# A change to a kernel

A Trainium2 kernel in Tile for eight cores. Each change is traced through the code before it is run; then its result is given, and at the end why.

## The inputs

From the reference program:

~~~python
kernel_name = 'mk_adj_preln_d2_adj_r2_bf4812'
~~~

The reference program's inputs, by name, type and shape, before any split over the cores:

~~~text
x: bfloat16 [8192, 128]
adj: bfloat16 [8192, 8192]
L0_gnn_h: bfloat16 [8192, 128]
L1_gnn_W_msg: bfloat16 [128, 128]
L1_gnn_b_msg: bfloat16 [128]
L1_gnn_W_ih: bfloat16 [384, 128]
L1_gnn_W_hh: bfloat16 [384, 128]
L1_gnn_b_ih: bfloat16 [384]
L1_gnn_b_hh: bfloat16 [384]
~~~

## The kernel

This version passes the check below.

~~~python
import random
from collections import Counter
from concourse import mybir
from concourse.replica_groups import get_cc_xor_peer_info
BF = mybir.dt.bfloat16
F32 = mybir.dt.float32
ACT = mybir.ActivationFunctionType
ALU = mybir.AluOpType
ENG = mybir.EngineType
CORES = ("core_a", "core_b", "hbm")
def input_shard_spec():
    return {"adj": (CORES, None), "x": (CORES, None), "L0_gnn_h": (CORES, None)}
def kernel(tc, ins, outs):
    nc = tc.nc
    adj, x, h = ins["adj"], ins["x"], ins["L0_gnn_h"]
    out = outs[0]
    def rows(ap):
        return ap.rearrange("(p t) f -> p (t f)", t=8)
    adj_v = adj.rearrange("(m b e) (R q k) -> b R e q m k", m=128, b=4, e=2, R=8, q=4)
    out_v = out.rearrange("(R p t) f -> p R (t f)", R=8, p=128, t=8)
    with (
        tc.sbuf_pool(name="big", bufs=1) as big,
        tc.sbuf_pool(name="land", bufs=6) as land,
        tc.sbuf_pool(name="const", bufs=1) as cp,
        tc.sbuf_pool(name="work", bufs=2) as wp,
        tc.sbuf_pool(name="gates", bufs=2) as gp,
        tc.psum_pool(name="psl1", bufs=1) as psl1,
        tc.psum_pool(name="psl0", bufs=2) as psl0,
        tc.psum_pool(name="psg", bufs=1) as psg,
        tc.psum_pool(name="pst", bufs=2) as pst,
    ):
        T = [big.tile([128, 32, 256], F32, name=f"T{b}") for b in range(4)]
        H0 = [big.tile([128, 8, 256], BF, name=f"H0_{k}") for k in range(4)]
        M1 = [big.tile([128, 8, 128], BF, name=f"M1_{t}") for t in range(8)]
        WHOLE = slice(0, 128)
        CUTS = [(WHOLE,), (slice(0, 64), slice(64, 128)), (slice(0, 96), slice(96, 128))]
        CUTS += [(slice(0, 64), slice(64, 96), slice(96, 128))]
        Y = [H0[b] for b in range(4)]
        xo = cp.tile([128, 8, 128], BF, name="xo")
        x_rows = rows(x)
        for k in range(2):
            nc.sync.dma_start(
                out=xo[:, 4 * k : 4 * k + 4, :].rearrange("p t f -> p (t f)"), in_=x_rows[:, 512 * k : 512 * k + 512]
            )
        ho = cp.tile([128, 8, 128], BF, name="ho")
        h0 = cp.tile([128, 8, 128], BF, name="h0")
        eps = cp.tile([128, 1], F32, name="eps")
        warm = cp.tile([128, 1], F32, name="warm")
        def stats(src, n, tag):
            st = wp.tile([128, n, 6], F32, name=f"st{tag}")
            mv = wp.tile([128, n, 2], F32, name=f"mv{tag}")
            for t in range(n):
                nc.vector.bn_stats(out=st[:, t, :], in_=src[:, t, :])
            for t in range(n):
                nc.vector.bn_aggr(out=mv[:, t, :], in_=st[:, t, :])
            return mv
        with (
            tc.collective(
                replica_groups=[list(range(8))], shared_outs=[t[:] for t in H0 + M1], sems=17
            ) as cc,
            tc.manual_schedule(engines={ENG.PE, ENG.DVE, ENG.Activation, ENG.Pool, ENG.SP}),
        ):
            def gather(k, dst, src):
                n = cc.remote_dma_broadcast_einops(dst, src, remote_sem=cc.sems[k], repeat="R p c -> S p R c")
                cc.wait_inc(cc.sems[k], n, acquire=[dst])
            def to_rank0(parts):
                count = Counter(k for k, *_ in parts)
                for arm in tc.SwitchCoreId([ENG.Pool, ENG.SP]):
                    me = arm.logical % 8
                    masks = [
                        get_cc_xor_peer_info(arm.logical - me + r, r, node_id_4=arm.node_id_4).peer_dma_mask
                        for r in range(8)
                    ]
                    peer = get_cc_xor_peer_info(arm.logical, me, node_id_4=arm.node_id_4)
                    waiting = []
                    for k, dst, ps, src, store in parts:
                        cc.remote_dma(
                            dst[ps, me, :], src, remote_sem=cc.sems[k], pid=peer.peer_pid,
                            routing_id=peer.peer_routing_id, dma_engine_mask=peer.peer_dma_mask,
                        )
                        waiting.append((dst[ps], store))
                        if me == 0 and len(waiting) == count[k]:
                            n = sum(bin(m).count("1") for m in masks) * count[k]
                            cc.wait_inc(cc.sems[k], n, acquire=[arrived for arrived, _ in waiting])
                            for arrived, store in waiting:
                                nc.sync.dma_start(out=store, in_=arrived)
                        if len(waiting) == count[k]:
                            waiting = []
            def load(k):
                t, R = divmod(k, 8)
                b, e = divmod(t, 2)
                A = land.tile([128, 4, 256], BF, name="A")
                nc.sync.dma_start(out=A[:], in_=adj_v[b, R, e])
                nc.vector.transpose(
                    out=T[b][:, 4 * R : 4 * R + 4, 128 * e : 128 * e + 128].rearrange("p c (r s) -> p s c r", s=4),
                    in_=A[:].rearrange("p s k -> p (s k)").bitcast(F32).rearrange("p (s r c) -> p s c r", s=4, c=4),
                )
            nc.vector.memset(eps[:], 1e-5)
            nc.vector.memset(warm[:], 1.0)
            nc.scalar.activation(warm[:], warm[:], ACT.Sqrt)
            def ln0_stats(k):
                mv = stats(xo[:, 2 * k : 2 * k + 2, :], 2, f"a{k}")
                sd = wp.tile([128, 2], F32, name=f"sd{k}")
                nc.scalar.activation(sd[:], mv[:, :, 1], ACT.Sqrt, bias=eps[:])
                return mv, sd
            def ln0_apply(k, mv, sd):
                rs = wp.tile([128, 2], F32, name=f"rs{k}")
                nc.vector.reciprocal(out=rs[:], in_=sd[:])
                hk = h0[:, 2 * k : 2 * k + 2, :]
                if k % 2 == 0:
                    for t in range(2):
                        nc.vector.tensor_scalar(
                            out=hk[:, t, :], in0=xo[:, 2 * k + t, :], scalar1=mv[:, t, 0:1], scalar2=rs[:, t : t + 1],
                            op0=ALU.subtract, op1=ALU.mult,
                        )
                    nc.vector.tensor_scalar_max(out=hk, in0=hk, scalar1=0.0)
                else:
                    nn = wp.tile([128, 2], F32, name=f"nn{k}")
                    nc.vector.scalar_tensor_tensor(
                        out=nn[:], in0=mv[:, :, 0], scalar=-1.0, in1=rs[:], op0=ALU.mult, op1=ALU.mult
                    )
                    for t in range(2):
                        nc.scalar.activation(
                            hk[:, t, :], xo[:, 2 * k + t, :], ACT.Relu, bias=nn[:, t : t + 1], scale=rs[:, t : t + 1]
                        )
                gather(k, H0[k][:], hk.rearrange("p t f -> p (t f)"))
            s0, s1 = ln0_stats(0), ln0_stats(1)
            ln0_apply(0, *s0)
            s2 = ln0_stats(2)
            ln0_apply(1, *s1)
            s3 = ln0_stats(3)
            ln0_apply(2, *s2)
            ln0_apply(3, *s3)
            nc.scalar.activation(warm[:], warm[:], ACT.Sigmoid)
            wn = cp.tile([128, 8, 128], BF, name="wn")
            wt = cp.tile([128, 8, 128], BF, name="wt")
            bias = cp.tile([128, 4], F32, name="bias")
            idf = cp.tile([128, 128], F32, name="idf")
            idb = cp.tile([128, 128], BF, name="idb")
            nc.gpsimd.memset(idf[:], 0.0)
            nc.gpsimd.affine_select(
                out=idf[:], in_=idf[:], compare_op=ALU.not_equal, fill=1.0, base=0,
                pattern=[[-1, 128]], channel_multiplier=1,
            )
            nc.gpsimd.memset(wn[:, 7, :], 0.0)
            HO = {8: (0, 256), 18: (256, 512), 37: (512, 1024)}
            def side_loads(k):
                if k == 5:
                    nc.sync.dma_start(out=wn[:, 0, :], in_=ins["L1_gnn_W_msg"][:, :])
                if k in HO:
                    lo, hi = HO[k]
                    nc.sync.dma_start(
                        out=ho[:].rearrange("p t f -> p (t f)")[:, lo:hi], in_=rows(h)[:, lo:hi]
                    )
                if k == 64:
                    for c in range(4):
                        for t, nm in ((1, "L1_gnn_W_ih"), (4, "L1_gnn_W_hh")):
                            nc.sync.dma_start(
                                out=wn[32 * c : 32 * c + 32, t : t + 3, :].rearrange("r t (a s) -> r (t a) s", s=32),
                                in_=ins[nm][:, 32 * c : 32 * c + 32].rearrange("(a r) s -> r a s", r=32),
                            )
                    nc.sync.dma_start(out=wn[0:3, 7, :], in_=ins["L1_gnn_b_ih"].rearrange("(o p) -> o p", o=3))
                    nc.sync.dma_start(out=wn[3:6, 7, :], in_=ins["L1_gnn_b_hh"].rearrange("(o p) -> o p", o=3))
                    nc.sync.dma_start(out=wn[6:7, 7, :], in_=ins["L1_gnn_b_msg"].rearrange("(o p) -> o p", o=1))
            wmT = wt[:, 0, :]
            wihT = [wt[:, 1 + i, :] for i in range(3)]
            whhT = [wt[:, 4 + i, :] for i in range(3)]
            bcol = cp.tile([128, 7], F32, name="bcol")
            b_r, b_z = bias[:, 0:1], bias[:, 1:2]
            b_in, b_hn, b_msg = bcol[:, 2:3], bcol[:, 5:6], bcol[:, 6:7]
            def weight_transposes(ts):
                for t in ts:
                    tp = pst.tile([128, 512], F32, name="tp")
                    tpb = tp[:].bitcast(BF)[:, 0:128]
                    nc.tensor.transpose(tpb, wn[:, t, :], idb[:])
                    if t < 7:
                        nc.scalar.copy(out=wt[:, t, :], in_=tpb)
                    else:
                        nc.scalar.copy(out=bcol[:], in_=tpb[:, 0:7])
                if 7 in ts:
                    nc.gpsimd.tensor_add(out=bias[:, 0:2], in0=bcol[:, 0:2], in1=bcol[:, 3:5])
            base = cp.tile([128, 8, 128], F32, name="base")
            x1 = base
            h1 = cp.tile([128, 8, 128], BF, name="h1")
            h1T = cp.tile([128, 8, 128], BF, name="h1T")
            acc1t = [psl1.tile([128, 512], F32, name=f"acc1_{b}") for b in range(2)]
            acc1 = [acc1t[b % 2][:, (b // 2) * 256 : (b // 2) * 256 + 256] for b in range(4)]
            def adjT(b, R, c, e):
                return T[b][:, 4 * R + c, :].bitcast(BF).rearrange("p (i e)->p i e", e=2)[:, :, e]
            def l0_mm(t, R, acc, js):
                b, e = divmod(t, 2)
                for j in js:
                    nc.tensor.matmul(
                        acc[:, 0:128], lhsT=adjT(b, R, j // 2, j % 2)[:, e * 128 : e * 128 + 128],
                        rhs=H0[j // 2][:, R, (j % 2) * 128 : (j % 2) * 128 + 128],
                        start=(R == 0 and j == 0), stop=(R == 7 and j == 7), skip_group_check=True,
                    )
            mhalf = cp.tile([128, 1], F32, name="mhalf")
            nc.gpsimd.memset(mhalf[:], -0.5)
            EARLY = (0,)
            unscaled, rstd, after_m = {}, {}, {}
            def post(t, acc):
                xt = x1[:, t, :]
                nc.vector.scalar_tensor_tensor(
                    out=xt, in0=acc[:, 0:128], scalar=0.9, in1=xt, op0=ALU.mult, op1=ALU.add
                )
                mv = stats(x1[:, t : t + 1, :], 1, "b")
                if t in EARLY:
                    hu = wp.tile([128, 128], BF, name="hu")
                    nc.vector.tensor_scalar(
                        out=hu[:], in0=xt, scalar1=mv[:, 0, 0:1], scalar2=0.0, op0=ALU.subtract, op1=ALU.max
                    )
                    unscaled[t] = hu
                rp = wp.tile([128, 1], F32, name="rp")
                ve = wp.tile([128, 1], F32, name="ve")
                nc.vector.tensor_scalar_add(out=ve[:], in0=mv[:, 0, 1:2], scalar1=1e-5)
                nc.gpsimd.tensor_tensor(out=rp[:], in0=ve[:], in1=mhalf[:], op=ALU.pow)
                nn = wp.tile([128, 1], F32, name="nn")
                nc.gpsimd.tensor_scalar(
                    out=nn[:], in0=rp[:], scalar1=mv[:, 0, 0:1], scalar2=-1.0, op0=ALU.mult, op1=ALU.mult
                )
                rstd[t] = rp
                later = [lambda: nc.scalar.activation(h1[:, t, :], xt, ACT.Relu, bias=nn[:], scale=rp[:])]
                if t in EARLY:
                    after_m[t] = later[0]
                else:
                    later[0]()
            def h_tr(src, dst):
                tp = pst.tile([128, 512], F32, name="tp")
                tpb = tp[:].bitcast(BF)[:, 0:128]
                nc.tensor.transpose(tpb, src, idb[:])
                nc.scalar.copy(out=dst, in_=tpb)
            def m_tr(t):
                if t in EARLY:
                    huT = wp.tile([128, 128], BF, name="huT")
                    h_tr(unscaled[t][:], huT[:])
                    unscaled[t] = huT
                else:
                    h1_tr(t)
            def h1_tr(t):
                h_tr(h1[:, t, :], h1T[:, t, :])
            def m_mm(t):
                mp = pst.tile([128, 512], F32, name="tp")
                hT = unscaled[t][:] if t in EARLY else h1T[:, t, :]
                nc.tensor.matmul(mp[:, 0:128], lhsT=hT, rhs=wmT, start=True, stop=True)
                m = wp.tile([128, 128], BF, name="m")
                if t in EARLY:
                    nc.scalar.mul(m[:], mp[:, 0:128], rstd[t][:])
                    after_m[t]()
                else:
                    nc.scalar.copy(out=m[:], in_=mp[:, 0:128])
                gather(4 + t, M1[t][:], m[:])
            opened = set()
            def l1_mm(t, b, es, half, ps=slice(0, 128), acc=None, key=None, last=False):
                c, e = divmod(t, 2)
                o = acc1_v[b][:, es, ps] if acc is None else acc
                key = b % 2 if key is None else key
                for R in range(4 * half, 4 * half + 4):
                    nc.tensor.matmul(
                        o, lhsT=M1[t][:, R, :], rhs=adjT(b, R, c, e).rearrange("k (e p) -> k e p", e=2)[:, es, ps],
                        start=(key not in opened), stop=(last and R == 4 * half + 3), skip_group_check=True,
                    )
                    opened.add(key)
            BOTH = slice(0, 2)
            acc1_v = [acc1[b].rearrange("f (e p) -> f e p", e=2) for b in range(4)]
            class Piece:
                def __init__(self, i, b, ps):
                    self.i, self.b, self.ps = i, b, ps
                    self.acc, self.bank = acc1_v[b][:, :, ps], b % 2
                    self.key = self.bank
                    if b == 3:
                        self.bank = i % 2
                        where = acc1[3] if self.bank else acc1[0]
                        self.acc = where[:, 0 : 2 * (ps.stop - ps.start)].rearrange("f (e p) -> f e p", e=2)
                        self.key = self.bank if i == 3 else f"piece {i}"
                    self.n = self.ps.stop - self.ps.start
                    self.hT = h1T[:, 2 * self.b : 2 * self.b + 2, self.ps]
                    self.zh, self.p1 = zhp[i % 2]
                def gate(self, nm, dt=F32):
                    return gp.tile([128, 2, 128], dt, name=nm)[:, :, self.ps]
                def last(self, half):
                    self.fill(7, BOTH, half, half == 1)
                def fill(self, t, es, half, last=False):
                    l1_mm(t, self.b, es, half, self.ps, self.acc[:, es, :], self.key, last)
                def relu(self):
                    self.msg = wp.tile([128, 2, self.n], BF, name=f"msg{self.n}")
                    nc.scalar.activation(self.msg[:], self.acc, ACT.Relu, bias=b_msg)
                def pre(self):
                    pool, names = (psg, ("ga", "gb")) if self.i % 2 == 0 else (psl0, ("acc0", "acc0"))
                    ga, gb = [pool.tile([128, 512], F32, name=nm) for nm in names]
                    n = self.n
                    self.g = g = [
                        gt[:, o : o + 2 * n].rearrange("f (e p) -> f e p", e=2)
                        for gt, o in ((ga, 0), (ga, 2 * n), (gb, 0), (gb, 2 * n))
                    ]
                    for k, first in ((0, True), (1, False), (3, True)):
                        nc.tensor.matmul(
                            g[k], lhsT=whhT[min(k, 2)], rhs=self.hT, start=first, stop=False, skip_group_check=True
                        )
                def gates(self):
                    for k in (0, 2, 1):
                        nc.tensor.matmul(
                            self.g[k], lhsT=wihT[k], rhs=self.msg[:], start=False, stop=True, skip_group_check=True
                        )
                def sig_r(self):
                    self.r = self.gate("gr")
                    nc.scalar.activation(self.r, self.g[0], ACT.Sigmoid, bias=b_r)
                def sig_z(self):
                    self.z = self.gate("gz", BF)
                    nc.scalar.activation(self.z, self.g[1], ACT.Sigmoid, bias=b_z)
                def rh(self):
                    self.n2 = self.gate("gn2")
                    nc.vector.scalar_tensor_tensor(
                        out=self.n2, in0=self.g[3], scalar=b_hn, in1=self.r, op0=ALU.add, op1=ALU.mult
                    )
                def add(self):
                    nc.vector.tensor_add(out=self.n2, in0=self.n2, in1=self.g[2])
                def tanh(self):
                    self.nn = self.gate("gnn", BF)
                    nc.scalar.activation(self.nn, self.n2, ACT.Tanh, bias=b_in)
                def zc(self):
                    self.c = self.gate("gzc", BF)
                    nc.vector.tensor_scalar(
                        out=self.c, in0=self.z, scalar1=-1.0, scalar2=1.0, op0=ALU.mult, op1=ALU.add
                    )
                def zhm(self):
                    nc.vector.tensor_mul(out=self.zh[:, :, self.ps], in0=self.z, in1=self.hT)
                def prod(self):
                    nc.vector.tensor_mul(out=self.p1[:, :, self.ps], in0=self.nn, in1=self.c)
                def total(self):
                    nc.vector.tensor_add(
                        out=self.p1[:, :, self.ps], in0=self.p1[:, :, self.ps], in1=self.zh[:, :, self.ps]
                    )
                def out_zh(self):
                    self.tp = pst.tile([128, 512], F32, name="tp")
                    self.back(self.zh, True, False)
                def out_p(self):
                    self.back(self.p1, False, True)
                def out_total(self):
                    self.tp = pst.tile([128, 512], F32, name="tp")
                    self.back(self.p1, True, True)
                def back(self, src, first, last):
                    for e in range(2):
                        nc.tensor.matmul(
                            self.tp[:, e * 128 : e * 128 + 128], lhsT=src[:, e, :], rhs=idb[:],
                            start=(first and e == 0), stop=last, skip_group_check=True,
                        )
                def send(self):
                    b, ps = self.b, self.ps
                    yb = cp.tile([128, 2, 128], BF, name=f"yb{self.i}")
                    nc.vector.tensor_add(
                        out=yb[ps], in0=self.tp[ps, 0:256].rearrange("p (t f) -> p t f", t=2),
                        in1=x1[ps, 2 * b : 2 * b + 2, :],
                    )
                    to_send.append((
                        12 + max(0, self.i - 1), Y[b], ps, yb[ps].rearrange("p t f -> p (t f)"), out_v[ps, :, 256 * b : 256 * b + 256]
                    ))
            to_send = []
            zhp = [[cp.tile([128, 2, 128], BF, name=f"{nm}{k}") for nm in ("zh", "p1")] for k in range(2)]
            for pair in zhp:
                for z in pair:
                    nc.gpsimd.memset(z[:], 0.0)
            ahead = list(range(64))
            def load_to(k):
                while ahead and ahead[0] <= k:
                    side_loads(ahead[0])
                    load(ahead.pop(0))
                    if not ahead:
                        side_loads(64)
            LEAD = [1, 2, 2, 3, 3, 3, 3, 3]
            UNIT = 0.53
            units = [(t, i, half) for i in range(8) for t in range(7) for half in range(2)]
            now, ready = 12.0, {}
            def arrive(k):
                late = 0.2 * (k >= 18) + 0.4 * (k >= 37) + 0.73 * max(0, (k - 2) // 8 - 1)
                return 24.6 + 0.794 * (k - 7) + late
            def fill_unit():
                for u in units:
                    t, i, half = u
                    if i < 6 and ready.get(t, 1e9) <= now and arrive(8 * i + 4 * half + 3) <= now:
                        units.remove(u)
                        l1_mm(t, i // 2, slice(i % 2, i % 2 + 1), half)
                        return True
                return False
            load_to(2)
            nc.gpsimd.tensor_copy(out=idb[:], in_=idf[:])
            load_to(4)
            accs, pending = {}, []
            def run_pending():
                nonlocal now
                for p in list(pending):
                    if p[0] <= now:
                        pending.remove(p)
                        p[1](*p[2:])
                        now += 0.07
            HEAD = 6
            for t in range(8):
                acc = psl0.tile([128, 512], F32, name="acc0")
                if t == 0:
                    load_to(HEAD)
                    for q in range(4):
                        for R in range(HEAD):
                            l0_mm(0, R, acc, (2 * q, 2 * q + 1))
                            now += 0.14
                    weight_transposes([0])
                    now = max(now, arrive(HEAD))
                for R in range(8):
                    if t == 0 and R < HEAD:
                        continue
                    k = 8 * t + R
                    load_to(k + LEAD[t])
                    while now < arrive(k):
                        run_pending()
                        if fill_unit():
                            now += UNIT / 2
                        else:
                            now += 0.1
                    for j in (0, 4):
                        run_pending()
                        l0_mm(t, R, acc, range(j, j + 4))
                        now += UNIT / 2
                    if R == 5 + 2 * (t == 0):
                        nc.gpsimd.tensor_scalar_mul(out=base[:, t, :], in0=ho[:, t, :], scalar1=0.1)
                        nc.gpsimd.tensor_add(out=base[:, t, :], in0=base[:, t, :], in1=xo[:, t, :])
                post(t, acc)
                start = max(now + 0.2, arrive(min(63, 8 * t + 7 + LEAD[t])))
                if t in EARLY:
                    pending.append((start + 1.3, m_tr, t))
                    pending.append((start + 1.9, m_mm, t))
                    pending.append((start + 3.5, h1_tr, t))
                    ready[t] = start + 5.2
                else:
                    pending.append((start + 2.65, m_tr, t))
                    pending.append((start + 3.3, m_mm, t))
                    ready[t] = start + (7.2 if t < 7 else 6.3)
            weights_at, weights_done = now + 6.0, False
            while now < ready[7]:
                run_pending()
                if not weights_done and weights_at <= now:
                    for t in (1, 4):
                        nc.vector.transpose(
                            out=wt[:, t : t + 3, :].rearrange("p t f -> p (t f)"),
                            in_=wn[:, t : t + 3, :].rearrange("p t f -> p (t f)"),
                        )
                    weight_transposes([7])
                    weights_done = True
                    now += 0.07
                if fill_unit():
                    now += UNIT / 2
                else:
                    now += 0.1
            for p in pending:
                p[1](*p[2:])
            LAT = {
                "PE": {"PE": 0.0, "ACT": 0.2, "DVE": 0.2},
                "ACT": {"PE": 0.175, "ACT": 0.13, "DVE": 0.155},
                "DVE": {"PE": 0.17, "ACT": 0.13, "DVE": 0.13},
            }
            def plan(cut, on_dve):
                pieces = [(b, WHOLE) for b in range(3)] + [(3, ps) for ps in cut]
                ops, done = [], {}
                def op(eng, dur, fn, *deps, bank=None, filler=False, behind=()):
                    ops.append((eng, dur, fn, deps, behind, bank, i, filler))
                    return len(ops) - 1
                for i, (b, ps) in enumerate(pieces):
                    P = Piece(i, b, ps)
                    n = P.n
                    f = n / 128
                    bank = P.bank
                    after = [done[i - 1 - (i > 3), "relu"]] if i > 3 else []
                    fill = []
                    for t in range(7):
                        for half in range(2):
                            es = [slice(e, e + 1) for e in range(2) if (t, 2 * b + e, half) in units]
                            if b == 3:
                                assert len(es) == 2
                                es = [BOTH]
                            for e in es:
                                fill.append(op(
                                    "PE", 0.265 * f * (e.stop - e.start), lambda P=P, args=(t, e, half): P.fill(*args),
                                    *after, bank=bank, filler=True,
                                ))
                    last0 = op("PE", 0.53 * f, lambda P=P: P.last(0), *fill, bank=bank)
                    last1 = op("PE", 0.53 * f, lambda P=P: P.last(1), last0, bank=bank)
                    free = [done[i - 2, "prod"], done[i - 2, "send"]] if i > 1 else []
                    pre = op("PE", 0.4 * f, P.pre, *free)
                    relu = done[i, "relu"] = op("ACT", 0.15 + 0.2 * f, P.relu, last1, *free, bank=bank)
                    gates = op("PE", 0.4 * f, P.gates, relu, pre)
                    r = op("ACT", 0.15 + 0.2 * f, P.sig_r, gates)
                    rh = op("DVE", 0.13 + 0.27 * f, P.rh, r)
                    z = op("ACT", 0.15 + 0.2 * f, P.sig_z, gates, r)
                    add = op("DVE", 0.07 + 0.27 * f, P.add, rh)
                    tanh = op("ACT", 0.19 + 0.2 * f, P.tanh, add)
                    zc = op("DVE", 0.07 + 0.07 * f, P.zc, z)
                    zhm = op("DVE", 0.07 + 0.135 * f, P.zhm, z)
                    prod = done[i, "prod"] = op("DVE", 0.07 + 0.135 * f, P.prod, tanh, zc)
                    if i < on_dve:
                        prod = done[i, "prod"] = op("DVE", 0.07 + 0.135 * f, P.total, prod, zhm)
                        o = op("PE", 0.14, P.out_total, prod, *free)
                    else:
                        ozh = op("PE", 0.14, P.out_zh, zhm, *free, behind=(prod,))
                        o = op("PE", 0.14, P.out_p, prod, ozh)
                    done[i, "send"] = op("DVE", 0.34, P.send, o)
                return ops, {done[i, "send"]: (ps.stop - ps.start) / 128 for i, (b, ps) in enumerate(pieces)}
            def schedule(ops, sends, bias):
                order, finish, clock, banks = [], {}, {"PE": 0.0, "ACT": 0.0, "DVE": 0.0}, {}
                left = list(range(len(ops)))
                while left:
                    best = None
                    for k in left:
                        eng, dur, fn, deps, behind, bank, i, filler = ops[k]
                        if any(d not in finish for d in (*deps, *behind)):
                            continue
                        est = max([clock[eng]] + [finish[d] + LAT[ops[d][0]][eng] for d in deps])
                        for other in ("PE", "ACT"):
                            if bank is not None and other != eng and (bank, other) in banks:
                                est = max(est, banks[bank, other] + LAT[other][eng])
                        key = (est + bias[k], filler, i, k)
                        if best is None or key < best[0]:
                            best = (key, est, k)
                    _, est, k = best
                    eng, dur, fn, deps, behind, bank, i, filler = ops[k]
                    clock[eng] = finish[k] = est + dur
                    if bank is not None:
                        banks[bank, eng] = finish[k]
                    left.remove(k)
                    order.append(k)
                issue = end = 0.0
                for k in sends:
                    part = sends[k]
                    issue = max(issue + 0.42, finish[k] + 1.08 + part)
                    end = max(end, issue + 1.03) + 1.456 * part
                return end, order
            plans = []
            for cut in CUTS:
                for on_dve in range(3, 4 + len(cut)):
                    ops, sends = plan(cut, on_dve)
                    for last in (0.0, 0.1, 0.2, 0.3):
                        bias = [-last * (i == len(sends) - 1 and not filler) for *_, i, filler in ops]
                        end, order = schedule(ops, sends, bias)
                        plans.append((end, len(plans), ops, sends, bias, order))
            rng = random.Random(1)
            for _, _, ops, sends, bias, _ in sorted(plans, key=lambda q: q[:2])[:4]:
                top = None
                for trial in range(200):
                    new = list(bias)
                    for k in rng.sample(range(len(ops)), rng.randint(1, 4)) if trial else ():
                        new[k] = rng.choice((0.0, rng.uniform(-0.5, 1.0)))
                    end, order = schedule(ops, sends, new)
                    if top is None or end <= top:
                        top, bias = end, new
                        plans.append((end, len(plans), ops, sends, bias, order))
            _, _, ops, _, _, order = min(plans, key=lambda q: q[:2])
            for k in order:
                ops[k][2]()
            to_rank0(to_send)
~~~

## The check

Each version is built for the chip and then run in the instruction-level simulator with its race detector on. The run must end, and the outputs must be finite and agree with the reference within bounds. A version can fail by a data race, a semaphore race, a deadlock, NaN or inf, wrong values, a read of memory that it has not written, or a refusal by the build. The simulator fills memory that was never written with NaN and refuses most reads of bytes that still belong to an earlier tile. Tile gives a tile its slot at its first write; tiles of one tag take their slots in the order in which the code first writes them, while other ready work may be reordered; a deadlock over slots is found when the kernel is built.

## Change 1, to the kernel above

~~~diff
--- before.py
+++ after.py
@@ -143,7 +143,7 @@
                 pattern=[[-1, 128]], channel_multiplier=1,
             )
             nc.gpsimd.memset(wn[:, 7, :], 0.0)
-            HO = {8: (0, 256), 18: (256, 512), 37: (512, 1024)}
+            HO = {8: (0, 256), 24: (256, 512), 37: (512, 1024)}
             def side_loads(k):
                 if k == 5:
                     nc.sync.dma_start(out=wn[:, 0, :], in_=ins["L1_gnn_W_msg"][:, :])
@@ -372,7 +372,7 @@
             units = [(t, i, half) for i in range(8) for t in range(7) for half in range(2)]
             now, ready = 12.0, {}
             def arrive(k):
-                late = 0.2 * (k >= 18) + 0.4 * (k >= 37) + 0.73 * max(0, (k - 2) // 8 - 1)
+                late = 0.2 * (k >= 24) + 0.4 * (k >= 37) + 0.73 * max(0, (k - 2) // 8 - 1)
                 return 24.6 + 0.794 * (k - 7) + late
             def fill_unit():
                 for u in units:
@@ -419,7 +419,7 @@
                         run_pending()
                         l0_mm(t, R, acc, range(j, j + 4))
                         now += UNIT / 2
-                    if R == 5 + 2 * (t == 0):
+                    if R == 7:
                         nc.gpsimd.tensor_scalar_mul(out=base[:, t, :], in0=ho[:, t, :], scalar1=0.1)
                         nc.gpsimd.tensor_add(out=base[:, t, :], in0=base[:, t, :], in1=xo[:, t, :])
                 post(t, acc)
~~~

### Trace

1. Hunks, in order.
 - Hunk 1: the key of the second `ho` chunk in `HO` goes from 18 to 24. It touches the SP load of columns 256:512 of `ho`, that is `ho[:, 2:4, :]`.
 - Hunk 2: the 0.2 step in `arrive(k)` moves from k >= 18 to k >= 24. This is build-time Python, and it sets emission order through `now`, `fill_unit` and `run_pending`.
 - Hunk 3: the two Pool instructions that build `base[:, t, :]` from `ho` and `xo` are emitted at R == 7 for every t; before, at R == 5 except t = 0.
 - No tile, tag, shape, bank or semaphore is added.

2. Hunk 1: is the later chunk traced before its first reader? `load_to` runs `side_loads(ahead[0])` and then `load(...)` for each k up to `k + LEAD[t]`. Columns 256:512 serve t = 2 and 3, and the first reader is t = 2. With `LEAD[2] = 2`, R = 5 has k = 21 and reaches `load_to(23)`: key 24 not yet issued. R = 6 has k = 22 and reaches `load_to(24)`, where the `ho` DMA is traced. At the old R == 5 the read would have come before the write.

3. Hunk 3 with hunk 1: at t = 2, R = 7, `load_to(25)` runs first, then the matmuls, then `tensor_scalar_mul(... in0=ho[:, t, :])`. The DMA was traced one trip earlier, so the RAW dependency exists and gets its semaphore. Other trips:
 - t = 0, R = 7: k = 7, `LEAD[0] = 1`, `load_to(8)` has issued columns 0:256. The HEAD branch skips only R < 6, so R = 7 is reached.
 - t = 1 uses columns 128:256, the same chunk.
 - t = 3 uses 384:512, long issued.
 - t = 4 needs key 37; at R = 7, k = 39 and loads reach 42, so it is issued.
 - t = 7 uses 896:1024, from the same DMA.
 Every reader has its writer ahead of it.

4. Does `post` still see `base`? `x1 = base`, and `post` reads `in1=xt` and overwrites it. `post(t, acc)` stands after the R loop, and the Pool pair is traced inside trip R = 7. The order base, then post holds for all eight t. Pool runs the pair immediately before post's `pow`; the second Pool instruction reads the same partitions as the first wrote, and Tile tracks that dependency. The cost is only a later DVE start.

5. Hunk 2: can the new clock emit a fill before its operand is traced? `fill_unit` needs `arrive(8 * i + 4 * half + 3) <= now`, and inside the main loop it is called only while `now < arrive(k)`. The new function is still nondecreasing, so the unit's index is below k, and `load_to(k + LEAD[t])` has already traced that load. `M1[t]`: `ready[t]` lies 3.3 to 3.9 after the `m_mm` time, and `run_pending` runs before each `fill_unit`, so the gather is traced first.

6. Could the shifted `pending` trips hold a slot? For t = 0, `rp`, `nn` and `hu` live until `m_mm(0)`, with `bufs=2`; the third `rp` is written in post(2). The pending entries of t = 0 run around the k = 9 to 14 trips, before k = 18 where the clock differs. `m` and `tp` are consumed in the call that makes them. No write waits on a later-traced reader.

7. Tail loop: are the weights still turned? `weights_at` is now + 6.0 and `ready[7]` at least now + 6.5. A step adds at most 0.265 before the next check, so the first trip at or past 6.0 is below 6.5 and `weights_done` is set. `wn` was loaded when `ahead` emptied.

8. A different set of remaining `units` may give a different plan. Units with i of 6 and 7 are never taken (`i < 6`), so `assert len(es) == 2` holds. Any order `schedule` returns respects `deps`: slots of `gp`, `pst` and `psl0` are guarded by `free` (prod and send of i-2). Piece 4 reopens bank 0 only after relu of piece 2. `opened` sets `start` at the first matmul emitted per key, whatever the order. The Trainium skill's PSUM page says `first_mm` clears bits, not data, across the bank, so a finished half keeps its values until read; open groups share one key.

9. Weighing: the riskiest access is the t = 2 read of `ho[:, 2, :]`, closed by `load_to(k + LEAD[t])` reaching 24 at R = 6. Nothing else loses a writer or an order. A small remainder lies in the changed searched schedule. Forecast: it should pass.

Verdict before the run: it passes the check (chance of passing: 95 in 100).

### Result

The version passed the check.

## Why change 1 passed

A near version read memory that it had not written, or went out of bounds:

~~~text
concourse.bass_interp.WorkerFailure: Worker process crashed during simulation: 1 (exit code 1), 2 (exit code 1), 3 (exit code 1), 4 (exit code 1), 5 (exit code 1), 6 (exit code 1), 7 (exit code 1), 8 (exit code 1)
Worker 1 raised RuntimeError: Attempt to read data for sbuf tensor ho_140 (id: 23) accessed memory that's uninitialized
(The other workers' errors are in this exception's `raised`, and on stderr.)
~~~

From that version to this one:

~~~diff
--- before.py
+++ after.py
@@ -144,5 +144,5 @@
             )
             nc.gpsimd.memset(wn[:, 7, :], 0.0)
-            HO = {8: (0, 256), 25: (256, 512), 37: (512, 1024)}
+            HO = {8: (0, 256), 24: (256, 512), 37: (512, 1024)}
             def side_loads(k):
                 if k == 5:
@@ -373,5 +373,5 @@
             now, ready = 12.0, {}
             def arrive(k):
-                late = 0.2 * (k >= 25) + 0.4 * (k >= 37) + 0.73 * max(0, (k - 2) // 8 - 1)
+                late = 0.2 * (k >= 24) + 0.4 * (k >= 37) + 0.73 * max(0, (k - 2) // 8 - 1)
                 return 24.6 + 0.794 * (k - 7) + late
             def fill_unit():
@@ -420,5 +420,5 @@
                         l0_mm(t, R, acc, range(j, j + 4))
                         now += UNIT / 2
-                    if R == 5 + 2 * (t == 0):
+                    if R == 7:
                         nc.gpsimd.tensor_scalar_mul(out=base[:, t, :], in0=ho[:, t, :], scalar1=0.1)
                         nc.gpsimd.tensor_add(out=base[:, t, :], in0=base[:, t, :], in1=xo[:, t, :])
~~~

The change could most easily break at `ho[:, 2, :]`. The rule comes from the code: a DMA is traced only when `load_to` reaches its key, and `base` must read afterwards. For t = 2, `LEAD[t]` is 2. With key 24 the load is traced at R = 6, where k = 22 and `load_to(24)` runs. `if R == 7:` places `tensor_scalar_mul` one trip later, at k = 23 after `load_to(25)`.

The near version had `25: (256, 512)` with `R == 5 + 2 * (t == 0)`. At t = 2, R = 5, k = 21, so `load_to(23)` had not traced the DMA when Pool read `ho`. Its message, "sbuf tensor ho_140 ... accessed memory that's uninitialized", fits this. The message names the tensor only, but the code leaves t = 2 as the one reader: every other t reads columns whose key `load_to` has already reached. Key 24 with R == 5 would stop at `load_to(23)` as well (not run), so the moved read is what protects. In the kernel before the change, key 18 was traced at t = 2, R = 0, by `load_to(18)`.

The moved step in `arrive` alters only the build-time clock, and through it the emission order and possibly the searched plan.

On a chip. No chip run of this version is shown, and a pass in the simulator leaves that open.

The trace in hindsight. The forecast was right. Steps 2 and 3 decided it: step 2 also said that the old R == 5 would read before the write, which the near version's run bears out for key 25; `load_to(23)` falls short of both keys.

Step 5 is false for t = 7: "3.3 to 3.9 after the `m_mm` time"; 6.3 - 3.3 gives 3.0. No entry of `units` has t = 7, so its point stands.

Step 7 is false: "A step adds at most 0.265 before the next check". `run_pending` adds 0.07 per due entry, so one entry gives 0.335 and two 0.405. Both stay below the 0.5 margin, and the conclusion holds.

Step 6 is false for `hu`, which it lets live until `m_mm(0)`: its last reader is the transpose in `m_tr(0)`, and `m_mm(0)` reads `huT`. The shorter life only helps, so its point stands.

The pass settles, for the simulator, step 9's doubt about the changed searched schedule.

To carry over. When a load is keyed to a loop counter with a lookahead, compute for the first consumer the trip that traces the load and the trip that reads it. Moving the load later must be matched by where the read stands.
